# A change to a kernel

A Trainium2 kernel in raw Bass. Each change is traced through the code before it is run; then its result is given, and at the end why.

## The inputs

The reference program's inputs, by name, type and shape:

~~~text
x: float32 [6250, 128]
src: int32 [100000]
dst: int32 [100000]
edge_type_32: int32 [100000]
node_type_16: int32 [6250]
L0_gnn_Wk: float32 [2, 16, 128, 128]
L0_gnn_Wq: float32 [2, 16, 128, 128]
L0_gnn_Wv: float32 [2, 16, 128, 128]
L0_gnn_Wa: float32 [2, 16, 128, 128]
L0_gnn_Watt: float32 [2, 8, 32, 16, 16]
L0_gnn_Wmsg: float32 [2, 8, 32, 16, 16]
L0_gnn_pri: float32 [2, 8, 32]
L0_gnn_skip: float32 [2, 16]
L0_gnn_ln_g: float32 [2, 128]
L0_gnn_ln_b: float32 [2, 128]
L0_gnn_ff_w: float32 [128, 128]
L0_gnn_ff_b: float32 [128]
~~~

## The kernel

This version passes the check below. Parts that the changes do not touch are left out, as marked.

~~~python
import numpy as np
import concourse.bass as bass
from concourse import mybir
from contextlib import ExitStack
P = 128
N, E, D, H, HS, RT, NT, L = 6250, 100000, 128, 8, 16, 32, 16, 2
NTILES = -(-N // P)
NPAD = NTILES * P
SORTED_TILES = NTILES - 1 + NT
GROUP = 4
GROUPS = SORTED_TILES // GROUP
ETILES = -(-E // P)
# ... lines 13 to 37 left out
READY, TILE, READ, WEIGH = range(STEP_WORDS)
# ... lines 39 to 49 left out
PARTS = len(X_PART)
Z_BANK, OUT_BANK = (1, 7), (3, 4)
IN_BANK, QKV_BANK, SPREAD_BANK, TABLE_BANK, TABLE_BANKS = 0, 1, (2, 3), 4, 4
KV_RING = 4
# ... lines 54 to 71 left out
def gnn_kernel(nc, x, src, dst, etype, ntype, Wk, Wq, Wv, Wa, Watt, Wmsg, pri, skip, ln_g, ln_b, ff_w, ff_b, out):
# ... lines 73 to 76 left out
    with ctx:
        def sb(name, shape, dt):
            return ctx.enter_context(nc.sbuf_tensor(name, shape, dt))
        def sem(name):
            return ctx.enter_context(nc.semaphore(name))
# ... lines 82 to 97 left out
        w_parts = dram("relation_weight_parts", [L, 2, 3, H, HS, RT * HS], BF16)
# ... lines 99 to 139 left out
        w_rel = spare[:, 0:4096].bitcast(BF16).rearrange("p (k n) -> p k n", k=2 * H)
        x_spread = spare[:, 4096:6144].bitcast(BF16).rearrange("p (r k w d) -> p r k w d", r=2, k=2 * H, w=PARTS)
        kv_left = spare[:, 6144:6144 + 4 * D].rearrange("p (r k d) -> p r k d", r=2, d=HS)
        arena = sb("arena", [P, 6656], F32)
        zero_words = one_less_alpha[:, :]
        rel_f = [region_a[:, 13050:13050 + 1024], arena[:, 0:1024]]
        rel_p = [[whole[:, at:at + 512].bitcast(BF16) for whole, at in places]
                 for places in (((region_a, 9900), (region_a, 10412), (region_a, 10924)), ((arena, 1024), (arena, 3072), (arena, 3584)))]
        hot_lo = arena[:, 0:NTILES * P // 2].bitcast(BF16).rearrange("p (c e) -> p c e", c=NTILES)
        hot_hi = arena[:, 3136:3136 + NTILES * SORTED_TILES].bitcast(BF16).rearrange("p (c k i) -> p c k i", c=NTILES, k=2)
        tile_is_type = arena[:, 4 * GROUP * D:4 * GROUP * D + SORTED_TILES * NT].rearrange("p (i t) -> p i t", t=NT)
        def take(whole, base, words, pattern, **sizes):
            return whole[:, base:base + words].rearrange(pattern, **sizes), base + words
        group_of = dict(pattern="p (a b) -> p a b", a=GROUP)
        pairs = dict(pattern="p (r a b) -> p r a b", r=2, a=GROUP)
        g_inT, o = take(arena, 0, GROUP * D, **group_of)
        g_th, o = take(arena, o, GROUP * D, **group_of)
        g_h, o = take(arena, o, GROUP * D, **group_of)
# ... lines 158 to 164 stand in the diff
        ring = lambda n, words: dict(pattern="p (r a b) -> p r a b", r=n, a=GROUP, b=words)
        o_in, o = take(region, 0, RING * GROUP * SUMC, **ring(RING, SUMC))
        o_res, o = take(region, o, RING * GROUP * D, **ring(RING, D))
        o_x, o = take(region, o, RING * GROUP * D, **ring(RING, D))
        o_inT, o = take(region, o, 2 * GROUP * D, **ring(2, D))
        o_th, o = take(region, o, 2 * GROUP * D, **ring(2, D))
        o_h, o = take(region, o, 3 * GROUP * D, **ring(3, D))
        o_hn, o = take(region, o, 2 * GROUP * D, **ring(2, D))
        o_hnT, o = take(region, o, 2 * GROUP * D, **ring(2, D))
        o_y, o = take(region, o, 3 * GROUP * D, **ring(3, D))
        o_out, o = take(region, o, 2 * GROUP * D, **ring(2, D))
        hn_shift, o = take(region, o, 2 * GROUP, "p (r t) -> p r t", r=2)
        junk2 = sb("junk2", [1, 1], F32)
        bn_in = sb("bn_in", [P, 2, GROUP, 6], F32)
        mean_var = sb("mean_var", [P, 2, GROUP, 2], F32)
        var_eps = sb("var_eps", [P, 2, 2, GROUP], F32)
        rstd = sb("rstd", [P, 2, 2, GROUP], F32)
        out_mean_var = sb("out_mean_var", [P, 2, GROUP, 2], F32)
        out_shift = sb("out_shift", [P, 2, GROUP], F32)
        onehots, o = take(arena, 0, ONEHOT_RING * QUAD * P, "p (r s e) -> p r s e", r=ONEHOT_RING, s=QUAD)
        score, o = take(arena, o, 2 * BLOCK * H, "p (r s h) -> p r s h", r=2, h=H)
        masked, o = take(arena, o, BLOCK * H, "p (i j h) -> p i j h", i=PER_CHUNK, h=H)
        first_seg, o = take(arena, o, CLEN, "p e -> p e")
        last_seg, o = take(arena, o, CLEN, "p e -> p e")
        bwd, o = take(arena, o, CLEN, "p e -> p e")
        edge_max, o = take(arena, o, CLEN, "p e -> p e")
        below_max, o = take(arena, o, BLOCK * H, "p (s h) -> p s h", h=H)
        places_words = arena[:, o:o + DST_RING * QUAD * P // 2]
        edge_places = places_words.bitcast(BF16).rearrange("p (r e) -> p r e", r=DST_RING)
        flags, o = take(arena, o + DST_RING * QUAD * P // 2, 4 * CLEN, "p (r k e) -> p r k e", r=2, k=2)
        row_words, o = take(arena, o, 2 * CHUNKS * H, "p n -> p n")
        carry_words, o = take(arena, o, 2 * H * (CHUNKS + 1), "p (n h j) -> p n h j", n=2, h=H)
# ... lines 197 to 205 left out
        bank = [ctx.enter_context(nc.psum_tensor(f"bank{i}", [P, 512], F32)) for i in range(8)]
# ... lines 207 to 216 left out
        slot_rows_ready, slot_rows_in = sem("slot_rows_ready"), sem("slot_rows_in")
        slot_calc, slot_T, slot_copied, flags_stored = sem("slot_calc"), sem("slot_T"), sem("slot_copied"), sem("flags_stored")
        prep_done, nodes_ready, types_known = sem("prep_done"), sem("nodes_ready"), sem("types_known")
        layer_const_in, alpha_exp, layer_const_ready = sem("layer_const_in"), sem("alpha_exp"), sem("layer_const_ready")
        weights_in = sem("weights_in")
        rel_in, rel_scaled, rel_cast, rel_left = sem("rel_in"), sem("rel_scaled"), sem("rel_cast"), sem("rel_left")
        parts_stored, w_rel_in = [sem(f"parts_stored{w}") for w in range(3)], sem("w_rel_in")
        pad_rows_stored = sem("pad_rows_stored")
        gathered = [sem(f"gathered{i}") for i in range(2)]
        res_in = [sem(f"res_in{i}") for i in range(2)]
        stored = [sem(f"stored{i}") for i in range(2)]
        agg_in = [sem(f"agg_in{i}") for i in range(2)]
        rows_loaded = [sem(f"rows_loaded{i}") for i in range(RING)]
        agg_zeroed = sem("agg_zeroed")
        in_ready, hn_shifted, y_ready = sem("in_ready"), sem("hn_shifted"), sem("y_ready")
        scattered = [sem(f"scattered{i}") for i in range(2)]
        inT_psum, inT_ready, z_psum, tanh_done = sem("inT_psum"), sem("inT_ready"), sem("z_psum"), sem("tanh_done")
# ... lines 234 to 240 stand in the diff
        q_in = [sem(f"q_in{i}") for i in range(4)]
        table_psum, stage_act, stage_dve = sem("table_psum"), sem("stage_act"), sem("stage_dve")
        table_stored = [sem(f"table_stored{i}") for i in range(STAGES)]
        rows_in = [sem(f"rows_in{r}") for r in range(ROW_RING)]
        rows_ready = sem("rows_ready")
        onehot_ready, onehotT_ready = sem("onehot_ready"), sem("onehotT_ready")
        places_stored = sem("places_stored")
        places_in = [sem(f"places_in{i}") for i in range(DST_RING)]
        q_psum, prod_ready, score_ready = sem("q_psum"), sem("prod_ready"), sem("score_ready")
        flags_in = [sem(f"flags_in{i}") for i in range(2)]
        masked_ready, masked_T, scans_ready, fwd_ended = sem("masked_ready"), sem("masked_T"), sem("scans_ready"), sem("fwd_ended")
        chunk_rows, carry_ready, carry_T, max_ready, max_T = (sem("chunk_rows"), sem("carry_ready"), sem("carry_T"),
                                                              sem("max_ready"), sem("max_T"))
        below_ready, exp_ready, lower_ready, rescale_psum = (sem("below_ready"), sem("exp_ready"), sem("lower_ready"),
                                                             sem("rescale_psum"))
        lower_exp, exp_kept = sem("lower_exp"), sem("exp_kept")
        cross_ready = sem("cross_ready")
# ... lines 258 to 348 left out
        def shifted(i, par, n):
            return i + (par + n) // 2, (par + n) % 2
        def is_pair(i):
            return not isinstance(i, int) or 0 <= i < GROUPS // 2
        class Block:
            def __init__(self, turn, at):
                self.turn, self.at, self.b = turn, at, TURN * turn + at
                self.par, self.half = at % 2, (TURN // 2) * turn + at // 2
                self.known = isinstance(turn, int)
                self.real = not self.known or 0 <= self.b < NBLOCKS
            def shift(self, n):
                return Block(self.turn, self.at + n)
            def quad(self, l, q):
                return self.b * QPB + (l * NQUADS + q)
        def ahead(block_, q, n):
            return (block_, q + n) if q + n < QPB else (block_.shift(1), q + n - QPB)
# ... lines 365 to 370 left out
        def late_quad(block_, q, first):
            return (block_.shift(-1), q - first) if q >= first else (block_.shift(-2), q - first + QPB)
        def wait(eng, semaphore, value):
            if not (isinstance(value, int) and value <= 0):
                eng.wait_ge(semaphore, value)
# ... lines 376 to 378 left out
            def step(self, instruction):
                instruction.then_inc(self.semaphore, 1)
                self.n = self.n + 1
                return self.n
            def wait(self, upto=None):
                self.eng.wait_ge(self.semaphore, self.n if upto is None else upto)
        def repeat(eng, count, body, chain=None):
# ... lines 386 to 395 left out
        class Tile:
            def __init__(self, n):
                self.n, self.j, self.g = n, n % GROUP, n // GROUP
                self.k, self.par, self.gpar = n % KV_RING, n % 2, self.g % 2
                self.real = 0 <= n < SORTED_TILES
            def shift(self, n):
                return Tile(self.n + n)
# ... lines 403 to 414 left out
        TILES = SORTED_TILES
# ... lines 416 to 421 left out
        def _(sp):
# ... lines 423 to 455 left out
            for h in range(H):
                sp.dma_start(rel_pri[h * HS:(h + 1) * HS, 0, :], pri[0, h:h + 1, :].to_broadcast([HS, RT])).then_inc(rel_in, 16)
# ... lines 458 to 465 left out
            def load_relations(l):
                for k, w in enumerate((Watt, Wmsg)):
                    for h in range(H):
                        sp.dma_start(rel_f[l][h * HS:(h + 1) * HS, k * RT * HS:(k + 1) * RT * HS].rearrange("d (t o) -> d t o", o=HS),
                                     w[l, h].rearrange("t d o -> d t o")).then_inc(rel_in, 16)
                for h in range(H):
                    sp.dma_start(rel_pri[h * HS:(h + 1) * HS, l, :], pri[l, h:h + 1, :].to_broadcast([HS, RT])).then_inc(rel_in, 16)
            def store_parts(l):
                for w in range(3):
                    sp.wait_ge(rel_cast, 3 * l + w + 1)
                    for k in range(2):
                        sp.dma_start(w_parts[l, k, w].rearrange("h d n -> (h d) n"),
                                     rel_p[l][w][:, k * RT * HS:(k + 1) * RT * HS]).then_inc(parts_stored[w], 16)
            def relation_weights(l):
                for w in range(3):
                    sp.wait_ge(parts_stored[w], 32 * (l + 1))
                    for k, s in ((k, s) for s in range(PARTS) if W_PART[s] == w for k in range(2)):
                        sp.dma_start(w_rel[s * HS:(s + 1) * HS, k * H:(k + 1) * H, :],
# ... lines 484 to 527 left out
            def attend(l):
# ... lines 529 to 543 left out
                for k in range(KV_RING):
                    sp.wait_ge(q_scattered[k], 16 * (TILES // KV_RING) * (l + 1))
                if l == 0:
                    sp.wait_ge(pad_rows_stored, 16)
                sp.wait_ge(table_psum, 2 * H * TILES * (l + 1))
                for k, part in enumerate(Q_PARTS):
                    sp.dma_start(q_rows[:, part], q_dram.rearrange("(c p) d -> p c d", p=P)[:, part]).then_inc(q_in[k], 16)
                for par in range(2):
                    sp.wait_ge(stored[par], 16 * HALF_GROUPS * (l + 1))
# ... lines 553 to 574 left out
            for par in range(2):
                sp.wait_ge(scattered[par], 64 * HALF_GROUPS)
        @block.gpsimd
        def _(pool):
# ... lines 579 to 585 left out
            for c in range(SCOLS):
                pool.indirect_dma_start(out=srow[:, c].rearrange("p k e -> p (k e)"), out_offset=None, in_=edge_rows,
                                        in_offset=bass.IndirectOffsetOnAxis(ap=slot_et_i[:, c:c + 1], axis=0)).then_inc(slot_rows_in, 16)
            def left_of(l, n):
                pool.wait_ge(rel_cast, 3 * l + n + 1)
                nc.gpsimd.tensor_tensor(rel_f[l], rel_f[l], rel_p[l][n], ALU.subtract).then_inc(rel_left, 1)
            pool.wait_ge(nodes_ready, 1)
            def fused(l):
                def gather_piece(tile):
                    g, t = tile.g, tile.j
                    if t == 0:
                        wait(pool, hnT_psum, g - 1)
                        wait(pool, stored[g % 2], 16 * (g // 2))
                    pool.indirect_dma_start(out=g_hn[:, g % 2, t], out_offset=None, in_=x,
                                            in_offset=bass.IndirectOffsetOnAxis(ap=gather_node[:, tile.n:tile.n + 1], axis=0)
                                            ).then_inc(gathered[g % 2], 16)
                def gather_agg(g):
                    pool.wait_ge(node_sums_stored, NODES_DONE)
                    wait(pool, inT_psum, g - 1)
                    for t in range(GROUP):
                        n = g * GROUP + t
                        pool.indirect_dma_start(out=g_in[:, g % 2, t], out_offset=None, in_=agg_nodes,
                                                in_offset=bass.IndirectOffsetOnAxis(ap=gather_node[:, n:n + 1], axis=0)
                                                ).then_inc(agg_in[g % 2], 16)
                def power(g):
# ... lines 611 to 631 stand in the diff
                    pool.wait_ge(stage_dve, V * (l * TILES + tile.n + 1))
                    pool.indirect_dma_start(out=table.rearrange("(n t) d -> n (t d)", t=RT),
                                            out_offset=bass.IndirectOffsetOnAxis(ap=scatter_node[:, tile.n:tile.n + 1], axis=0),
                                            in_=stage[:, tile.n % STAGES].rearrange("p t n -> p (t n)"), in_offset=None,
                                            bounds_check=N - 1, oob_is_err=False).then_inc(table_stored[tile.n % STAGES], 16)
                for tile in STEPS + [Tile(SORTED_TILES)]:
                    if tile.shift(-1).real:
                        store_table(tile.shift(-1))
                    if l and tile.j == 3 and 0 <= tile.g + 2 < GROUPS:
                        power(tile.g + 2)
                    if tile.shift(2).real:
                        split_kv(tile.shift(2))
                        store_q(tile.shift(2))
                    if l == 0 and tile.n in REL_LEFT:
                        left_of(1, REL_LEFT.index(tile.n))
                    if l and tile.j == 1 and tile.group(3).real:
                        gather_agg(tile.g + 3)
                    coming = tile.shift(2 * GROUP + 2)
                    if l == 0 and coming.real:
                        gather_piece(coming)
            def finish():
# ... lines 653 to 662 left out
                def scatter(g):
                    pool.wait_ge(out_ready, g + 1)
                    for t in range(GROUP):
                        n = g * GROUP + t
                        pool.indirect_dma_start(out=out, out_offset=bass.IndirectOffsetOnAxis(ap=scatter_node[:, n:n + 1], axis=0),
                                                in_=o_out[:, g % 2, t], in_offset=None, bounds_check=N - 1, oob_is_err=False
# ... lines 669 to 674 left out
            def attend(l):
                for r in range(STAGES):
                    pool.wait_ge(table_stored[r], 16 * stage_uses(r) * (l + 1))
                def gather(quad):
# ... lines 679 to 683 left out
                    for s in range(QUAD):
# ... lines 685 to 687 left out
                        pool.indirect_dma_start(out=rows[:, r, s], out_offset=None, in_=table,
                                                in_offset=bass.IndirectOffsetOnAxis(ap=key_of[:, n:n + 1], axis=0)
# ... lines 690 to 694 left out
                def store_sums(c):
                    pool.indirect_dma_start(out=agg_dram, out_offset=bass.IndirectOffsetOnAxis(ap=place_row[:, c:c + 1], axis=0),
                                            in_=sums[:, c], in_offset=None,
# ... lines 698 to 719 left out
        def _(act):
            chain = Chain(act, act_chain)
            act.wait_ge(type_in, 32)
            for k, w in enumerate((Watt, Wmsg)):
                for h in range(H):
                    act.dma_start(rel_f[0][h * HS:(h + 1) * HS, k * RT * HS:(k + 1) * RT * HS].rearrange("d (t o) -> d t o", o=HS),
# ... lines 726 to 728 left out
            def cast_of(l, n):
# ... lines 730 to 733 left out
                nc.scalar.copy(rel_p[l][n], rel_f[l]).then_inc(rel_cast, 1)
# ... lines 735 to 747 left out
            def fused(l):
                if l:
                    layer_constants(0)
                def evict(tile, heads):
                    r, stored_ = stage_free(l, tile)
                    wait(act, table_stored[r], stored_)
                    for k in heads:
                        act.wait_ge(table_psum, 2 * H * (l * TILES + tile.n) + k + 1)
                        nc.scalar.copy(stage[:, r, :, k * HS:(k + 1) * HS],
                                       bank[TABLE_BANK + k % TABLE_BANKS][:, :].rearrange("p (t o) -> p t o", t=RT)).then_inc(stage_act, 1)
                def turn_hn(tile):
                    act.wait_ge(hnT_psum, l * GROUPS + tile.g + 1)
                    wait(act, qkv_psum, l * TILES + tile.n)
                    nc.scalar.copy(g_hnT, by_tile(bank[SPREAD_BANK[1]])).then_inc(hnT_ready, 1)
                def keep_qkv(tile):
                    act.wait_ge(qkv_psum, l * TILES + tile.n + 1)
                    for half in range(2):
# ... lines 765 to 773 stand in the diff
                    nc.scalar.copy(g_inT, by_tile(bank[IN_BANK])).then_inc(inT_ready, 1)
                def gate(tile):
                    act.wait_ge(z_psum, tile.g + 1)
                    wait(act, z_used, tile.g)
                    nc.scalar.activation(g_th, by_tile(bank[IN_BANK]), ACT.Tanh, scale=0.5).then_inc(tanh_done, 1)
                def step(tile):
                    if l == 0 and tile.n in PREP_GATES:
                        act.wait_ge(prep_done, PREP_GATES.index(tile.n) + 1)
                    coming = tile.group(2)
                    if tile.real:
                        evict(tile, ACT_HEADS[0:2])
                    if tile.j == 1 and tile.group(1).real:
                        turn_hn(tile.group(1))
                    if l and tile.j == 3 and tile.group(3).real and tile.n != -1:
                        turn_in(tile.group(3))
                    if l and tile.j == 0 and coming.real:
                        gate(coming)
                    if tile.real:
                        evict(tile, ACT_HEADS[2:4])
                    if tile.shift(2).real:
                        keep_qkv(tile.shift(2))
                    if l and tile.j in (1, 2) and coming.g >= 2 and coming.real:
                        scale_res(0, g_res, coming.g, coming.gpar, coming.g // 2, (2 * tile.j - 2, 2 * tile.j - 1))
                    if tile.real:
                        evict(tile, ACT_HEADS[4:6])
                    if l == 0 and tile.n in REL_CAST:
                        cast_of(1, REL_CAST.index(tile.n))
                    if tile.real:
                        evict(tile, ACT_HEADS[6:])
                    if l and tile.n == -1:
                        turn_in(tile.group(3))
# ... lines 805 to 810 left out
            def finish():
# ... lines 812 to 819 left out
                def turn_in(g):
                    act.wait_ge(inT_psum, GROUPS + g + 1)
                    wait(act, z_psum, GROUPS + g - 1 if g >= 2 else 0)
                    nc.scalar.copy(o_inT[:, g % 2], by_tile(bank[0])).then_inc(inT_ready, 1)
# ... lines 824 to 859 left out
            def attend(l):
# ... lines 861 to 872 left out
                def step(block_, q):
                    marked = late_quad(block_, q, FIRST_WEIGHED)
                    before = block_.shift(-1)
                    if q == FIRST_WEIGHED and before.real:
                        act.wait_ge(below_ready, before.b + (l * NBLOCKS + 1))
                        wait(act, weighted, before.quad(l, 0))
                        nc.scalar.activation(bank[EXP_BANK][:, 0:BLOCK * H].rearrange("p (s h) -> p s h", s=BLOCK), below_max[:, :, :],
                                             ACT.Exp).then_inc(exp_ready, 1)
                    if marked[0].real:
                        exponentials(*marked)
                    if q == FIRST_WEIGHED and before.real:
                        act.wait_ge(lower_ready, before.b + (l * NBLOCKS + 1))
                        nc.scalar.activation(lower[:, :], lower[:, :], ACT.Exp).then_inc(lower_exp, 1)
                    if marked[0].real:
                        mark(*marked)
# ... lines 888 to 890 left out
                for par in range(2):
                    act.wait_ge(stored[par], 16 * HALF_GROUPS * (l + 1))
# ... lines 893 to 912 left out
        def _(pe):
# ... lines 914 to 955 left out
            def fused(l):
# ... lines 957 to 959 left out
                def build(tile, heads):
                    for k in heads:
                        if k % H == 0:
                            pe.wait_ge(spreadT_ready[k // H], l * TILES + tile.n + 1)
                        used = l * TILES + tile.n if k >= TABLE_BANKS else l * TILES + tile.n - 1
# ... lines 965 to 968 left out
                def turn_hn(tile, before):
                    if l:
                        pe.wait_ge(hn_ready, tile.g + 1)
                    else:
                        pe.wait_ge(gathered[tile.gpar], 64 * (tile.g // 2) + 64)
                    wait(pe, spreadT_ready[1], l * TILES + before.n + 1)
                    for t in range(GROUP):
                        ins = nc.tensor.transpose(bank[SPREAD_BANK[1]][:, t * P:(t + 1) * P], g_hn[:, tile.gpar, t], ident[:, :])
                    ins.then_inc(hnT_psum, 1)
                def turn_spread(tile, half):
                    pe.wait_ge(spread_ready, l * TILES + tile.n + 1)
                    wait(pe, spreadT_ready[half], l * TILES + tile.n)
                    if half == 1 and tile.j == 2 and tile.group(1).real:
                        pe.wait_ge(hnT_ready, l * GROUPS + tile.g + 2)
                    for k in range(H):
                        ins = nc.tensor.transpose(bank[SPREAD_BANK[half]][:, :].bitcast(BF16)[:, k * P:(k + 1) * P],
                                                  x_spread[:, tile.par, half * H + k].rearrange("p w d -> p (w d)"), identb[:, :])
                    ins.then_inc(spread_T[half], 1)
# ... lines 987 to 993 stand in the diff
                    pe.wait_ge(in_ready, tile.g + 1)
                    wait(pe, z_used, tile.g)
                    for t in range(GROUP):
                        ins = nc.tensor.transpose(bank[IN_BANK][:, t * P:(t + 1) * P], g_in[:, tile.gpar, t, H:SUMC], ident[:, :])
                    ins.then_inc(inT_psum, 1)
                def project_in(tile, types):
                    pe.wait_ge(inT_ready, tile.g + 1)
                    for t in range(GROUP):
                        ins = nc.tensor.matmul(bank[IN_BANK][:, t * D:(t + 1) * D], g_inT[:, t],
                                               w_a[:, bass.ds(types[t], 1), :].rearrange("p a n -> p (a n)"), start=True, stop=True)
                    ins.then_inc(z_psum, 1)
                def step(tile):
                    if tile.n == 0:
                        pe.wait_ge(w_rel_in, 16 * 2 * PARTS * (l + 1))
                    new, spread, coming = tile.shift(3), tile.shift(1), tile.group(2)
                    new_types = tile_types(new.n, 1) if new.real else None
                    in_types = tile_types(coming.n, GROUP) if l and tile.j == 0 and coming.real else None
                    if tile.real:
                        build(tile, range(0, 4))
                    if tile.j == 1 and tile.group(1).real:
                        turn_hn(tile.group(1), tile)
                    if l and tile.j == 3 and tile.group(3).real and tile.n != -1:
                        turn_in(tile.group(3))
                    if l and tile.j == 0 and coming.real:
                        project_in(coming, in_types)
                    if tile.real:
                        build(tile, range(4, 8))
                    if spread.real:
                        turn_spread(spread, 0)
                    if tile.real:
                        build(tile, range(8, 12))
                    if new.real:
                        project_qkv(new, new_types)
                    if tile.real:
                        build(tile, range(12, 16))
                    if spread.real:
                        turn_spread(spread, 1)
                    if l and tile.n == -1:
                        turn_in(tile.group(3))
                    if l == 0 and 0 <= tile.n - SLOT_TILE < SCOLS:
                        turn_slots(tile.n - SLOT_TILE)
                    if l == 0 and 0 <= tile.n - SLOT_TILE - SCOLS < 2:
                        turn_columns(tile.n - SLOT_TILE - SCOLS)
# ... lines 1037 to 1081 left out
            def attend(l):
# ... lines 1083 to 1107 left out
                def step(block_, q):
                    before = block_.shift(-1)
                    turn_no = before.b + (l * NBLOCKS + 1)
                    if before.real and q == FIRST_SUMMED:
                        pe.wait_ge(cross_ready, turn_no)
                        nc.tensor.matmul(bank[CHAIN_BANK][:, 0:H], cross_hot[:, :], lower[:, :], start=True, stop=True).then_inc(rescale_psum, 1)
                    late = late_quad(block_, q, FIRST_SUMMED)
                    if late[0].real:
                        sum_quad(*late)
                    if block_.real:
                        coming = ahead(block_, q, Q_AHEAD)
                        if coming[0].real:
                            fetch_q(*coming, slot_tile(block_.b, q + Q_AHEAD))
                    if not before.real:
                        return
                    if q == 0:
                        pe.wait_ge(masked_ready, turn_no)
                        for n in range(PER_CHUNK):
                            ins = nc.tensor.transpose(bank[CHAIN_BANK][:, n * P:(n + 1) * P],
                                                      masked[:, n].rearrange("p j h -> p (j h)"), ident[:, :])
                        ins.then_inc(masked_T, 1)
                    if q == 1:
                        pe.wait_ge(fwd_ended, turn_no)
                        pe.wait_ge(scans_ready, turn_no)
                        by_head = ident[:, :].rearrange("p (j h) -> p h j", h=H)
                        for n, column in enumerate((fwd_end[:, :], first_seg[:, CLEN - 1:CLEN], bwd[:, 0:1], last_seg[:, 0:1])):
                            ins = nc.tensor.matmul(bank[CHAIN_BANK][0:1, n * P:(n + 1) * P].rearrange("o (h j) -> o h j", h=H),
                                                   column, by_head, start=True, stop=True)
                        ins.then_inc(chunk_rows, 1)
                    if q == 2:
                        pe.wait_ge(carry_ready, turn_no)
                        for n in range(2):
                            ins = nc.tensor.matmul(bank[CHAIN_BANK][:, n:n + 1], carry_rows[0:1, n].rearrange("o j h -> o (j h)"),
                                                   ones[0:1, 0:1], start=True, stop=True)
                        ins.then_inc(carry_T, 1)
                    if q == 3:
                        pe.wait_ge(max_ready, turn_no)
                        for n in range(PER_CHUNK):
                            ins = nc.tensor.transpose(bank[CHAIN_BANK][:, n * P:(n + 1) * P], edge_max[:, n * P:(n + 1) * P], ident[:, :])
                        ins.then_inc(max_T, 1)
# ... lines 1148 to 1152 left out
                pe.wait_ge(stage_act, A * TILES * (l + 1))
                pe.wait_ge(stage_dve, V * TILES * (l + 1))
# ... lines 1155 to 1170 left out
        def _(dve):
# ... lines 1172 to 1176 left out
            def scale_relations(l):
                dve.wait_ge(rel_in, 16 * 3 * H * (l + 1))
                link(v.tensor_scalar(rel_pri[:, l], rel_pri[:, l], HS ** -0.5, None, ALU.mult))
                att = rel_f[l][:, 0:RT * HS].rearrange("p (t o) -> p t o", o=HS)
                v.tensor_tensor(att, att, bc(rel_pri[:, l], 2, HS), ALU.mult).then_inc(rel_scaled, 1)
# ... lines 1182 to 1239 left out
            chain.step(v.tensor_tensor(last_of, last_of, full_end, ALU.subtract))
            link(v.tensor_tensor(first_tile, first_tile, tiles_t, ALU.subtract))
# ... lines 1242 to 1295 left out
            def left_of_first(n):
                dve.wait_ge(rel_cast, n + 1)
                v.tensor_tensor(rel_f[0], rel_f[0], rel_p[0][n], ALU.subtract).then_inc(rel_left, 1)
# ... lines 1299 to 1315 left out
            link(v.scalar_tensor_tensor(later_at, tile_of_node, float(SPAN), turn_of, ALU.mult, ALU.subtract))
# ... lines 1317 to 1322 left out
            link(v.tensor_tensor(later_at, later_at, span_no, ALU.subtract))
# ... lines 1324 to 1327 left out
            link(v.scalar_tensor_tensor(slot_quad, slot_no, 1.0 / QUAD, slot_dt, ALU.mult, ALU.subtract))
# ... lines 1329 to 1334 left out
            link(v.tensor_tensor(bounds, starts, iota_free[:, 0:NTILES - 1], ALU.subtract))
            link(v.tensor_tensor(quad_cmp, bc(slot_no[:, 0:2], 2, NTILES - 1), bc(bounds, 1, 2), ALU.subtract))
# ... lines 1337 to 1340 left out
            link(v.tensor_tensor(s_loc, srow[:, :, 0, :], bc(slot_base, 2, P), ALU.subtract))
# ... lines 1342 to 1384 left out
            def divide(messages, total):
                link(v.tensor_scalar(total, total, 1e-30, None, ALU.max))
                link(v.reciprocal(total, total))
                v.tensor_tensor(messages, messages, bc(total, 3, HS), ALU.mult).then_inc(in_ready, 1)
            def statistics(par, kind, tiles, mean_var_, ready):
                for t in range(GROUP):
                    chain.step(v.bn_stats(bn_in[:, par, t, :], tiles(t)))
                chain.wait()
                dve.sem_inc(passed, 1)
                for t in range(GROUP):
                    chain.step(v.bn_aggr(mean_var_[:, par, t, :], bn_in[:, par, t, :]))
                chain.wait()
                v.tensor_scalar(var_eps[:, par, kind], mean_var_[:, par, :, 1], EPS, None, ALU.add).then_inc(ready, 1)
            def fused(l):
                if l:
                    layer_constants(0)
                def evict(tile, heads):
                    r, stored_ = stage_free(l, tile)
                    wait(dve, table_stored[r], stored_)
                    for k in heads:
                        dve.wait_ge(table_psum, 2 * H * (l * TILES + tile.n) + k + 1)
                        v.tensor_copy(stage[:, r, :, k * HS:(k + 1) * HS],
                                      bank[TABLE_BANK + k % TABLE_BANKS][:, :].rearrange("p (t o) -> p t o", t=RT)).then_inc(stage_dve, 1)
                def turn_spread(tile, half):
                    dve.wait_ge(spread_T[half], l * TILES + tile.n + 1)
# ... lines 1410 to 1415 stand in the diff
                def open_gate(tile):
                    z = bank[IN_BANK][:, :].rearrange("p (t d) -> p t d", t=GROUP)
                    wait(dve, hn_ready, tile.g)
                    dve.wait_ge(tanh_done, tile.g + 1)
                    v.scalar_tensor_tensor(g_h, g_th, 1.0, z, ALU.add, ALU.mult).then_inc(z_used, 1)
                def add_res(tile, half):
                    par, g, hh, res = tile.gpar, tile.g, g_h, g_res[:, tile.gpar]
                    dve.wait_ge(z_used, g + 1)
                    dve.wait_ge(res_scaled, 2 * g + (half + 1))
                    for t in (2 * half, 2 * half + 1):
                        chain.step(v.scalar_tensor_tensor(hh[:, t], hh[:, t], half_alpha[:, g * GROUP + t:g * GROUP + t + 1], res[:, t],
                                                          ALU.mult, ALU.add))
                    chain.wait()
                    for t in (2 * half, 2 * half + 1):
                        chain.step(v.bn_stats(bn_in[:, par, t, :], hh[:, t]))
                def variance(tile):
                    par = tile.gpar
                    chain.wait()
                    for t in range(GROUP):
                        chain.step(v.bn_aggr(mean_var[:, par, t, :], bn_in[:, par, t, :]))
                    chain.wait()
                    v.tensor_scalar(var_eps[:, par, 0], mean_var[:, par, :, 1], EPS, None, ALU.add).then_inc(var_ready, 1)
                def centre(tile):
                    par, hh = tile.gpar, g_h
                    dve.wait_ge(rstd_ready, tile.g + 1)
                    for t in range(GROUP):
                        chain.step(v.tensor_scalar(hh[:, t], hh[:, t], mean_var[:, par, t, 0:1], rstd[:, par, 0, t:t + 1],
                                                   ALU.subtract, ALU.mult))
# ... lines 1444 to 1451 left out
                def step(tile):
                    early, late = tile.group(1), tile.group(2)
                    if l == 0 and tile.n == PREP_GATES[1]:
                        dve.wait_ge(flags_stored, 32)
                        dve.wait_ge(places_stored, 16)
                        dve.wait_ge(pad_rows_stored, 16)
                        v.memset(junk2[:, :], 0.0).then_inc(prep_done, 1)
                    if tile.real:
                        turn_spread(tile, 1)
                        evict(tile, DVE_HEADS[0:2])
                    if l == 0 and tile.n == REL_SCALE:
                        scale_relations(1)
                    if l and tile.j == 0 and early.real:
                        scale(early)
                    if l and tile.j == 2 and late.real:
                        add_res(late, 0)
                    if l and tile.j == 3 and late.real:
                        variance(late)
                    if tile.real:
# ... lines 1471 to 1476 stand in the diff
                        offset(early)
                    if l and tile.j == 1 and late.real:
                        open_gate(late)
                    if l and tile.j == 2 and late.real:
                        add_res(late, 1)
                    if tile.real:
                        evict(tile, DVE_HEADS[6:])
                    if l and tile.j == 3 and late.real:
                        centre(late)
                    if l and tile.j == 2 and tile.group(3).real:
                        divide_in(tile.group(3))
                    if l == 0 and 0 <= tile.n - SLOT_TILE - 1 < SCOLS:
                        keep_slots(tile.n - SLOT_TILE - 1)
                    if l == 0 and 0 <= tile.n - SLOT_TILE - 1 - SCOLS < 2:
                        keep_columns(tile.n - SLOT_TILE - 1 - SCOLS)
                for tile in STEPS:
                    step(tile)
            def finish():
# ... lines 1495 to 1511 left out
                def shift(g):
                    dve.wait_ge(rstd_ready, GROUPS + g + 1)
                    wait(dve, hn_ready, GROUPS + g - 1 if g >= 2 else 0)
                    v.scalar_tensor_tensor(hn_shift[:, g % 2], mean_var[:, g % 2, :, 0], -1.0, rstd[:, g % 2, 0],
                                           ALU.mult, ALU.mult).then_inc(hn_shifted, 1)
# ... lines 1517 to 1530 left out
                for i in range(-4, GROUPS + 1):
                    if real(i + 1):
                        shift(i + 1)
# ... lines 1534 to 1541 left out
            def attend(l):
# ... lines 1543 to 1555 left out
                def head_sums(block_, q):
                    quad = block_.quad(l, q)
                    dve.wait_ge(prod_ready, quad + 1)
                    v.tensor_reduce(score[:, block_.par, q * QUAD:(q + 1) * QUAD, :],
                                    bank[Q_BANK[q_place(block_, q)]][:, :].rearrange("p (s h o) -> p s h o", s=QUAD, h=H),
                                    AX.X, ALU.add).then_inc(score_ready, 1)
                def weigh(block_, q, read):
# ... lines 1563 to 1566 left out
                    v.tensor_tensor(part[:, :, H:SUMC].rearrange("p s (h o) -> p s h o", h=H), msg,
                                    bc(bank[EXP_BANK][:, q * QUAD * H:(q + 1) * QUAD * H].rearrange("p (s h) -> p s h", s=QUAD), 3, HS),
# ... lines 1569 to 1584 left out
                def scale_crossing(b, tile):
# ... lines 1586 to 1591 left out
                    link(v.tensor_tensor(messages, messages, bc(rescale[:, :], 2, HS), ALU.mult))
                def find_maxima(block_, q, place):
                    b, old, half = block_.b + 1, block_.par, block_.half
# ... lines 1595 to 1643 left out
                    if (q, place) == (4, 0):
# ... lines 1645 to 1647 left out
                        v.tensor_tensor(by_half(below_max[:, :, :]), masked[:, :],
                                        bank[CHAIN_BANK][:, 0:CLEN].rearrange("p (i j h) -> p i j h", i=PER_CHUNK, h=H),
                                        ALU.subtract).then_inc(below_ready, 1)
                        chain.step(v.tensor_tensor(lower[:, :], carry_in[0:1, 0, 0, :, 0], bank[CHAIN_BANK][0:1, 0:H], ALU.subtract))
# ... lines 1652 to 1659 left out
                def step(block_, q):
                    late, weigh_next = late_quad(block_, q, FIRST_ADDED), late_quad(block_, q, FIRST_WEIGHED)
                    adding, weighing, before = late[0].real, weigh_next[0].real, block_.shift(-1)
                    if block_.real:
                        multiply(block_, q, rows_read(block_, q), step_words(block_, q, READ, 1, ROW_RING - 1)[0])
                    if adding:
                        tile = step_words(block_, q, TILE, 1, NTILES - 1)[0]
                    if adding and q == FIRST_ADDED:
                        scale_crossing(before.b, tile)
                    weigh_place = 0 if not block_.real and q != FIRST_WEIGHED else 3
                    for place in range(4):
                        if place == 0 and adding:
                            add(*late, tile)
                        if place == weigh_place and weighing:
                            weigh(*weigh_next, step_words(block_, q, WEIGH, 1, ROW_RING - 1)[0])
                        coming = ahead(block_, q, Q_AHEAD + 1)
                        if place == 0 and coming[0].real:
                            turned(*coming)
                        if place == 1 and block_.real:
                            head_sums(block_, q)
                        if before.real:
                            find_maxima(before, q, place)
# ... lines 1682 to 1685 left out
                dve.wait_ge(table_psum, 2 * H * TILES * (l + 1))
# ... lines 1687 to 1726 left out
~~~

## The check

Each version is built for the chip and then run in the instruction-level simulator with its race detector on. The run must end, and the outputs must be finite and agree with the reference within bounds. A version can fail by a data race, a semaphore race, a deadlock, NaN or inf, wrong values, a read of memory that it has not written, or a refusal by the build. The simulator fills memory that was never written with NaN and refuses most reads of bytes that still belong to an earlier tile.

## Change 1, to the kernel above

~~~diff
--- before.py
+++ after.py
@@ -158,7 +158,8 @@
         g_hnT, o = take(arena, o, GROUP * D, **group_of)
         g_hn, o = take(arena, o, 2 * GROUP * D, **pairs)
         g_res, o = take(arena, o, 2 * GROUP * D, **pairs)
-        kvq, o = take(arena, o, KV_RING * 3 * D, "p (r n) -> p r n", r=KV_RING)
+        q_kept, o = take(arena, o, KV_RING * D, "p (r n) -> p r n", r=KV_RING)
+        o += KV_RING * 2 * D
         spread_words, o = take(arena, o, 2 * H * P // 2, "p n -> p n")
         x_spreadT = spread_words.bitcast(BF16).rearrange("p (k n) -> p k n", k=2 * H)
         g_in, o = take(wqf, NT * 4 * D, 2 * GROUP * SUMC, **pairs)
@@ -234,7 +235,8 @@
         var_ready, out_var_ready, rstd_ready = sem("var_ready"), sem("out_var_ready"), sem("rstd_ready")
         hn_ready, res_scaled = sem("hn_ready"), sem("res_scaled")
         hnT_psum, hnT_ready, out_psum, out_ready = sem("hnT_psum"), sem("hnT_ready"), sem("out_psum"), sem("out_ready")
-        qkv_psum, upper_ready, kvq_ready, spread_ready = sem("qkv_psum"), sem("upper_ready"), sem("kvq_ready"), sem("spread_ready")
+        qkv_psum, upper_ready, q_ready, spread_ready = sem("qkv_psum"), sem("upper_ready"), sem("q_ready"), sem("spread_ready")
+        left_ready = sem("left_ready")
         spread_T = [sem(f"spread_T{i}") for i in range(2)]
         spreadT_ready = [sem(f"spreadT_ready{i}") for i in range(2)]
         q_scattered = [sem(f"q_scattered{i}") for i in range(KV_RING)]
@@ -611,21 +613,17 @@
                     pool.wait_ge(var_ready, g + 1)
                     nc.gpsimd.tensor_tensor(rstd[:, g % 2, 0:1], var_eps[:, g % 2, 0:1], minus_half[:, 0:1], ALU.pow).then_inc(rstd_ready, 1)
                 def split_kv(tile):
-                    k = tile.k
-                    pool.wait_ge(kvq_ready, l * TILES + tile.n + 1)
-                    pool.wait_ge(upper_ready, l * TILES + tile.n + 1)
-                    kv = kvq[:, k, D:3 * D].rearrange("p (k d) -> p k d", d=HS)
+                    pool.wait_ge(left_ready, l * TILES + tile.n + 1)
                     left = kv_left[:, tile.par]
                     spread = x_spread[:, tile.par]
-                    chain.step(nc.gpsimd.tensor_tensor(left, kv, spread[:, :, 0, :], ALU.subtract))
-                    chain.wait()
                     chain.step(nc.gpsimd.tensor_copy(spread[:, :, 3:6, :], bc(left, 2, 3)))
                     chain.wait()
                     nc.gpsimd.tensor_tensor(spread[:, :, 6:8, :], bc(left, 2, 2), bc(spread[:, :, 3, :], 2, 2),
                                             ALU.subtract).then_inc(spread_ready, 1)
                 def store_q(tile):
+                    pool.wait_ge(q_ready, l * TILES + tile.n + 1)
                     pool.indirect_dma_start(out=q_dram, out_offset=bass.IndirectOffsetOnAxis(ap=scatter_node[:, tile.n:tile.n + 1], axis=0),
-                                            in_=kvq[:, tile.k, 0:D], in_offset=None,
+                                            in_=q_kept[:, tile.k], in_offset=None,
                                             bounds_check=N - 1, oob_is_err=False).then_inc(q_scattered[tile.k], 16)
                 def store_table(tile):
                     pool.wait_ge(stage_act, A * (l * TILES + tile.n + 1))
@@ -765,9 +763,8 @@
                         wait(act, spread_T[half], l * TILES + tile.n - 1)
                     heads = bank[QKV_BANK][:, D:3 * D].rearrange("p (k d) -> p k d", d=HS)
                     nc.scalar.copy(x_spread[:, tile.par, :, 0:3, :], bc(heads, 2, 3)).then_inc(upper_ready, 1)
-                    wait(act, spread_ready, l * TILES + tile.n + 1 - KV_RING)
                     wait(act, q_scattered[tile.k], 16 * (tile.n // KV_RING) + 16 * (TILES // KV_RING) * l)
-                    nc.scalar.copy(kvq[:, tile.k], bank[QKV_BANK][:, 0:3 * D]).then_inc(kvq_ready, 1)
+                    nc.scalar.copy(q_kept[:, tile.k], bank[QKV_BANK][:, 0:D]).then_inc(q_ready, 1)
                 def turn_in(tile):
                     act.wait_ge(inT_psum, tile.g + 1)
                     wait(act, z_psum, tile.g)
@@ -987,7 +984,8 @@
                 def project_qkv(tile, types):
                     pe.wait_ge(hnT_ready, l * GROUPS + tile.g + 1)
                     wait(pe, upper_ready, l * TILES + tile.n)
-                    wait(pe, kvq_ready, l * TILES + tile.n)
+                    wait(pe, q_ready, l * TILES + tile.n)
+                    wait(pe, left_ready, l * TILES + tile.n)
                     nc.tensor.matmul(bank[QKV_BANK][:, 0:3 * D], g_hnT[:, tile.j],
                                      w_qkv[:, bass.ds(types[0], 1), :].rearrange("p a n -> p (a n)"), start=True, stop=True).then_inc(qkv_psum, 1)
                 def turn_in(tile):
@@ -1410,6 +1408,11 @@
                     wait(dve, table_psum, 2 * H * (l * TILES + tile.n - 1) + (half + 1) * H)
                     v.tensor_copy(x_spreadT[:, half * H:(half + 1) * H, :],
                                   bank[SPREAD_BANK[half]][:, :].bitcast(BF16).rearrange("p (k n) -> p k n", k=H)).then_inc(spreadT_ready[half], 1)
+                def keep_left(tile):
+                    dve.wait_ge(upper_ready, l * TILES + tile.n + 1)
+                    wait(dve, spread_ready, l * TILES + tile.n - 1)
+                    heads = bank[QKV_BANK][:, D:3 * D].rearrange("p (k d) -> p k d", d=HS)
+                    v.tensor_tensor(kv_left[:, tile.par], heads, x_spread[:, tile.par, :, 0, :], ALU.subtract).then_inc(left_ready, 1)
                 def divide_in(tile):
                     dve.wait_ge(agg_in[tile.gpar], 64 * (tile.g // 2) + 64)
                     divide(g_in[:, tile.gpar, :, H:SUMC].rearrange("p t (h o) -> p t h o", h=H), g_in[:, tile.gpar, :, 0:H])
@@ -1471,6 +1474,8 @@
                         evict(tile, DVE_HEADS[2:4])
                     if tile.shift(1).real:
                         turn_spread(tile.shift(1), 0)
+                    if tile.shift(2).real:
+                        keep_left(tile.shift(2))
                     if tile.real:
                         evict(tile, DVE_HEADS[4:6])
                     if l and tile.j == 0 and early.real:
~~~

### Trace

1. Hunks in order.
- Arena: `kvq` (4 × 384 words) becomes `q_kept` (4 × 128 words) plus a skip of `KV_RING * 2 * D` = 1024 words.
- Semaphores: `kvq_ready` is renamed `q_ready`; `left_ready` is new.
- Pool: `split_kv` loses its waits on `kvq_ready` and `upper_ready` and the first subtract, and waits on `left_ready`; `store_q` waits on `q_ready` and reads `q_kept[:, tile.k]`.
- ACT `keep_qkv`: the wait on `spread_ready` goes; the second copy moves `bank[QKV_BANK][:, 0:D]` into `q_kept` and raises `q_ready`.
- PE `project_qkv`: waits on `q_ready` and `left_ready`.
- DVE: new `keep_left` reads `bank[QKV_BANK][:, D:3 * D]` and `x_spread[:, par, :, 0, :]`, writes `kv_left[:, par]`.
- DVE `step`: `keep_left(tile.shift(2))` after `turn_spread(tile.shift(1), 0)`.

2. Space. Old: 4 × 3 × 128 = 1536 words. New: 512 + 1024 = 1536, so `spread_words` keeps its offset. `q_kept` slot k now starts at k × 128, not k × 384, all inside the old `kvq` range. Constants: NTILES = 49, TILES = 48 + 16 = 64, GROUPS = 16. One semaphore is added against the 256 on the core, of which some are reserved, that the Trainium skill, "Trainium Architecture — The Big Picture", gives; the printed lists are below that.

3. Operands of `keep_left`. `heads` is [128, 16, 16] fp32 from PSUM (256 columns, d = 16). `x_spread[:, par, :, 0, :]` is [128, 16, 16] bf16 in SBUF: `spare[:, 4096:6144]` is 4096 bf16 = 2 × 16 × w × d, with w = 8 from the slices up to `6:8` and d = 16. `kv_left[:, par]` is 256 fp32 words as [128, 16, 16]. VectorE may read PSUM, and only one tensor input comes from there. Only one input is in SBUF, so the two-input quadrant hang does not arise. The instruction is legal.

4. Writers of its inputs. Tile m = 0, layer 0: PE's matmul raises `qkv_psum` to 1; ACT waits `qkv_psum >= 1`, copies `heads` into `x_spread[:, 0, :, 0:3, :]` and raises `upper_ready` to 1; DVE waits `upper_ready >= 1`. Both the matmul and part 0 of the spread are complete before the subtract. The same holds for m = 30 (value 31) and for layer 1, m = 63 (value 128).

5. Is `kv_left[:, par]` overwritten while Pool reads tile m − 2's values? `wait(dve, spread_ready, l * TILES + tile.n - 1)`: for m = 2 the value is 1, raised by Pool's last instruction for tile 0, which reads `left`; the copy before it is closed by `chain.wait()`. For m = 0 and 1 the value is −1 and 0 and is skipped, with no earlier printed user. For layer 1, m = 0 the value is 63, tiles up to 62, the last of parity 0. Closed by that wait.

6. Pool's dropped waits. `left_ready >= m + 1` follows DVE's wait on `upper_ready >= m + 1`, which follows ACT's waits on `spread_T[half] >= m − 1`. So Pool's writes to `spread[:, :, 3:8]` still come after PE's transposes of tile m − 2 by a chain of semaphores. PE's `turn_spread` waits `spread_ready >= m + 1`, which through the same chain covers parts 0:3. `store_q` used to lean on the `kvq_ready` wait in `split_kv`; it now has `pool.wait_ge(q_ready, ...)` of its own.

7. ACT's dropped wait. `spread_ready >= m + 1 − 4` guarded Pool's read of the k and v columns of `kvq`, which no longer exist. `q_kept[:, k]` is read only by the scatter, and `wait(act, q_scattered[tile.k], 16 * (tile.n // KV_RING) + ...)` stays: m = 5 waits 16 on `q_scattered[1]`, tile 1's scatter. ACT's write of `x_spread[:, par, :, 0:3]` for tile m against DVE's read of part 0 for tile m − 2: `qkv_psum >= m + 1` follows PE's `left_ready >= m`. Ordered.

8. PE's overwrite of bank 1. `project_qkv(m)` waits `upper_ready`, `q_ready` and `left_ready` all `>= m`, the three readers of tile m − 1. For m = 1 each must be 1. All readers have finished before the matmul writes.

9. Is there a cycle? PE in step n issues `project_qkv(n + 3)` after `build(n, 8..12)` and `turn_spread(n + 1, 0)`, needing `left_ready >= n + 3`, that is `keep_left(n + 2)` in DVE's step n. Ahead of it DVE needs `spread_T[0]` for tile n + 1 and the evictions `DVE_HEADS[0:4]`. `keep_left(n + 2)` needs ACT's `keep_qkv(n + 2)` of step n, on which PE already waited through `upper_ready`, and `spread_ready >= n + 1`, tile n, made in Pool's step n − 2. `DVE_HEADS` is left out, so whether `DVE_HEADS[0:4]` lie below head 12 cannot be read. No printed wait closes a loop. `STEPS` must begin at −3 or lower for `tile.shift(3)`, so `keep_left(0)` is issued at step −2 and the counts reach 64 per layer.

10. Who reads bank 1 at once? ACT issues two copies out of it: columns 128:384, raising `upper_ready`, then columns 0:128, raising `q_ready`. DVE's read of columns 128:384 is released by `upper_ready` alone. ACT's second copy waits only on `q_scattered[tile.k]`; for m = 0 to 3 in layer 0 that value is 0 and the wait is skipped. Does any other wait order the two? `keep_left` has no wait on `q_ready`. Before it on DVE stand `evict` (`table_stored`, `table_psum`) and `turn_spread(m − 1, 0)` (`spread_T[0] >= m`, `table_psum`), which come from PE work before `project_qkv(m + 1)`, the first PE instruction to wait on `q_ready >= m + 1`. `spread_ready >= m − 1` concerns tile m − 2. In the other direction ACT waits on no `left_ready`, and `qkv_psum >= m + 1` implies only `left_ready >= m`. So for tile 0 the ScalarE read of `bank[1][:, 0:128]` and the VectorE read of `bank[1][:, 128:384]`, both on all 128 partitions, are unordered, and both are released by the end of the same copy.

11. Does read against read on disjoint columns count? The Trainium skill, "PSUM — Partial Sum Buffer", states that two different engines on one bank and quadrant at the same time collide, ScalarE read with VectorE read included and disjoint columns included, and that guarding must go by bank. In the old code only ACT read this bank, and Pool worked from the SBUF copy. The new pair is a PSUM bank conflict, present at every tile from m = 0.

12. Values. The subtract takes fp32 k and v less their bf16 part, as Pool did from the fp32 copy in `kvq`; the arithmetic is unchanged.

13. Weighing. Space, operands, slot reuse and counts close. The deadlock question rests on unseen head lists and shows nothing in print. The missing order between ACT's `q_kept` copy and DVE's `keep_left` on `bank[QKV_BANK]` exists on every schedule and first at tile 0 of layer 0. The forecast is a data race by PSUM bank conflict.

Verdict before the run: it fails with a data race (chance of passing: 22 in 100).

### Result

The version failed with a data race.

~~~text
PsumBankConflict: PSUM bank conflict (core 0): DVE READ(bank1) and the earlier Activation READ(bank1) both use PSUM bank 1, partitions 0-31, and nothing orders them: the earlier instruction is Activation instruction #23 and engine DVE is only synchronized with Activation instructions through #22.
Prior Instruction I-13979 : ACT TensorCopy out=[dt.float32@arena_set+4096:[[6656, 128], [1, 128]]] in=[dt.float32@bank1_set:[[512, 128], [1, 128]]]  update:S[q_ready]++1
Current Instruction I-41529 : DVE TensorTensor wait:S[upper_ready]>=1 out=[dt.float32@sums_set+6144:[[6664, 128], [1, 256]]] in=[dt.float32@bank1_set+128:[[512, 128], [1, 256]], dt.bfloat16@sums_set+8192:[[13328, 128], [128, 16], [1, 16]]] op=AluOpType.subtract  update:S[left_ready]++1
~~~

## Trying a fix

Step 10 found this fault. Activation #23 is the copy into `q_kept` that raises `q_ready`, the prior read of `bank1`. The DVE subtract waits only on `upper_ready` >= 1, hence Activation through #22. A wait on `q_ready` in `keep_left` must order the second read.

~~~diff
--- before.py
+++ after.py
@@ -1411,4 +1411,5 @@
                 def keep_left(tile):
                     dve.wait_ge(upper_ready, l * TILES + tile.n + 1)
+                    dve.wait_ge(q_ready, l * TILES + tile.n + 1)
                     wait(dve, spread_ready, l * TILES + tile.n - 1)
                     heads = bank[QKV_BANK][:, D:3 * D].rearrange("p (k d) -> p k d", d=HS)
~~~

`keep_left` now starts after both ScalarE reads, and the next tile's matmul still waits on `left_ready`, so bank 1 has one user at a time. The new wait adds no cycle: `project_qkv` already needs that `q_ready` count, and the copy needs only the scatter of four tiles earlier. No space or count changes. The remaining risk is a second fault hidden behind tile 0, in unseen head lists or in reuse between layers. Chance of passing: 83 in 100.

The patched version passed the check.

The pass confirms that the `q_ready` wait cures the race and that no second fault hid behind it in the simulator; the patched version was not run on a chip. It gives up the overlap of the subtract with ACT's second copy. The forecast's "needs only the scatter of four tiles earlier" holds for `wait(act, q_scattered[tile.k], ...)`, but `keep_qkv` first waits on `qkv_psum` too.

## Why change 1 failed

The deciding rule comes from the Trainium skill, "PSUM — Partial Sum Buffer": two engines on one bank and quadrant at once collide, even read against read on disjoint columns. Before the change both printed reads of the projection stood on ACT's queue, and Pool worked from `kvq` in SBUF. By that page a chip would be harmed when the reads overlap, with error status 1004 and wrong values for the readers (not run on a chip).

The trace in hindsight. Step 10 decided it and step 11 supplied the rule; both hold on the deciding point. Step 10 does count `table_stored` as PE work, though Pool's `store_table` raises it, for an earlier tile. Step 9 rested on left-out lines (`DVE_HEADS`, `STEPS`), step 2 on partly printed semaphore lists, and step 11's remark that only ACT read the bank holds for the printed projection reads alone. The patched version keeps `left_ready` and PE's wait on it and ran to its end in the simulator, which settles the deadlock doubt of step 9 and the semaphore count of step 2. The trace named no second fault, and the run showed none.

To carry over. When a change moves a read of a PSUM bank to a second engine, list every access that the first engine makes to the same quadrants of that bank, and check that a wait orders each of them before or after the new read, not only the one whose data is needed. Disjoint columns and read-only access do not exempt the pair; different quadrants do.
